# A change to a kernel

A Trainium2 kernel in Tile. Each change is traced through the code before it is run; then its result is given, and at the end why.

## The inputs

From the reference program:

~~~python
kernel_name = 'mk_prb_d2_jaxref_r8_1bbb47'
~~~

The reference program's inputs, by name, type and shape:

~~~text
L0_attn_x: float32 [2, 1024, 256]
L0_attn_Wq: float32 [256, 256]
L0_attn_bq: float32 [256]
L0_attn_Wk: float32 [256, 64]
L0_attn_bk: float32 [64]
L0_attn_Wv: float32 [256, 64]
L0_attn_bv: float32 [64]
L0_attn_Wo: float32 [256, 256]
L0_attn_bo: float32 [256]
L0_ffn_w_gating: float32 [2, 256, 1024]
L0_ffn_w_linear: float32 [1024, 256]
L1_attn_wq: float32 [256, 256]
L1_attn_wk: float32 [256, 256]
L1_attn_wv: float32 [256, 256]
L1_attn_wo: float32 [256, 256]
L1_attn_inv_freq: float32 [8]
L1_ffn_w_gate_up: float32 [2048, 256]
L1_ffn_w_proj: float32 [256, 1024]
~~~

## The kernel

This version passes the check below. Parts that the changes do not touch are left out, as marked.

~~~python
from contextlib import ExitStack
import concourse.bass as bass
import concourse.tile as tile
from concourse import mybir
from concourse.masks import make_identity
from concourse._compat import with_exitstack
F32 = mybir.dt.float32
BF = mybir.dt.bfloat16
I32 = mybir.dt.int32
U16 = mybir.dt.uint16
AF = mybir.ActivationFunctionType
ALU = mybir.AluOpType
AX = mybir.AxisListType
PSUM = bass.MemoryType.PSUM
P = 128
NB = 2
T = 1024
D = 256
NT = NB * T // P
HID = 1024
NHC = HID // P
NH0, KV0, HD0 = 32, 8, 8
MAIN = [(0, 0), (0, 1), (1, 0), (1, 1), (0, 2), (2, 0)]
REST = [(48, 1, 2), (56, 2, 1), (112, 2, 2)]
NMAIN = len(MAIN) * HD0
AUG = 120
ROWS = AUG + 3
NEG = -1e30
RATE = 540.0
LEAD = 20
LN_EPS = 1e-5
RMS_EPS = 2.0**-23
# ... lines 33 to 35 left out
def two_layers(ctx: ExitStack, tc: tile.TileContext, a: dict, out: bass.AP):
    nc = tc.nc
    cp = ctx.enter_context(tc.tile_pool(name="const", bufs=1))
    x_flat = a["x"].rearrange("b t d -> (b t) d")
    xs = []
    for i in range(NT):
        x_i = cp.tile([P, D], F32, tag=f"x{i}", name=f"x{i}")
        nc.sync.dma_start(out=x_i, in_=x_flat[i * P : (i + 1) * P, :])
        xs.append(x_i)
    xnT = [cp.tile([P, 2, 512], F32, tag=f"xnT{n}", name=f"xnT{n}") for n in range(4)]
    ident = cp.tile([P, P], F32, tag="ident", name="ident")
    make_identity(nc, ident)
    ident_bf = cp.tile([P, P], BF, tag="ident_bf", name="ident_bf")
    nc.vector.tensor_copy(ident_bf, ident)
    mask_q = cp.tile([P, P], BF, tag="mask_q", name="mask_q")
    mask_k = cp.tile([P, P], BF, tag="mask_k", name="mask_k")
    for m, sign in ((mask_q, 1), (mask_k, -1)):
        nc.gpsimd.memset(m, 0.0)
        nc.gpsimd.affine_select(
            out=m, in_=m, compare_op=ALU.is_ge, fill=NEG, base=0, pattern=[[-sign, P]], channel_multiplier=sign
        )
    groups = cp.tile([P, P], BF, tag="groups", name="groups")
# ... lines 58 to 60 left out
    ones = cp.tile([P, 1], F32, tag="ones", name="ones")
    nc.vector.memset(ones, 1.0)
    rope = cp.tile([P, 2, T], F32, tag="rope", name="rope")
    bo_bc = cp.tile([P, D], F32, tag="bo", name="bo_bc")
    bv_bc = cp.tile([P, 64], F32, tag="bv", name="bv_bc")
    bq = cp.tile([P, 2, 2], F32, tag="bq", name="bq")
    bk = cp.tile([64, 2], F32, tag="bk", name="bk")
    def load_small():
        nc.sync.dma_start(out=rope, in_=a["rope0"])
        nc.sync.dma_start(out=bo_bc, in_=a["bo"][None, :].to_broadcast([P, D]))
        nc.sync.dma_start(out=bv_bc, in_=a["bv"][None, :].to_broadcast([P, 64]))
        nc.sync.dma_start(out=bq, in_=a["bq"])
        nc.sync.dma_start(out=bk, in_=a["bk"])
    def load_weights(names):
        w = []
        for name in names:
            n = a[name].shape[1]
            t = cp.tile([P, 2, n], F32, tag=name, name=name)
            nc.sync.dma_start(out=t, in_=a[name].rearrange("(k p) n -> p k n", p=P))
            w.append(t)
        return w
    wgu = cp.tile([P, 2, 2 * HID], F32, tag="wgu", name="wgu")
    wp = cp.tile([P, NHC, D], F32, tag="wp", name="wp")
    def rsqrt(pool, src, n, eps, name):
        v = pool.tile([P, n], F32, tag="rs_v", name=f"rs_v{name}")
        s = pool.tile([P, n], F32, tag="rs_s", name=f"rs_s{name}")
        y = pool.tile([P, n], F32, tag="rs_y", name=f"rs_y{name}")
        nc.vector.tensor_scalar(v, src, eps, None, ALU.add)
        nc.scalar.activation(s, v, AF.Sqrt)
        nc.vector.reciprocal(y, s)
        nc.vector.tensor_mul(s, y, y)
        nc.vector.tensor_mul(s, s, v)
        nc.vector.tensor_scalar(s, s, -0.5, 1.5, ALU.mult, ALU.add)
        nc.vector.tensor_mul(y, y, s)
        return y
    def layernorm(L):
        with tc.tile_pool(name=f"ln{L}", bufs=3) as lp, tc.tile_pool(name=f"ln{L}ps", bufs=4, space=PSUM) as pp:
            for b in range(NB):
                mv = lp.tile([P, 8, 2], F32, tag="mv", name=f"mv{L}_{b}")
                for i in range(8):
                    st = lp.tile([P, 6], F32, tag="st", name=f"st{L}_{b}_{i}")
# ... lines 102 to 104 left out
                for c in range(2):
                    ps = [pp.tile([P, 512], F32, tag="t", name=f"lnt{L}_{b}_{c}_{k}") for k in range(2)]
                    for i in range(4):
                        n = 4 * c + i
                        xn = lp.tile([P, D], F32, tag="xn", name=f"xn{L}_{b}_{n}")
# ... lines 110 to 116 left out
    def e4m3(pool, dst, src, n, check, name):
        wide = src.dtype == F32
        e = pool.tile([P, n], I32 if wide else U16, tag="e4_e", name=f"e4e{name}")
# ... lines 120 to 124 left out
        s = pool.tile([P, n], F32, tag="e4_s", name=f"e4s{name}")
        nc.gpsimd.tensor_tensor(s, src, m, ALU.add)
        nc.vector.tensor_tensor(dst, s, m, ALU.subtract)
        if check:
            y = pool.tile([P, n], BF, tag="e4_y", name=f"e4y{name}")
            nc.vector.tensor_scalar(y, dst, E4_BIG, None, ALU.mult)
            nc.vector.scalar_tensor_tensor(dst, y, 0.0, dst, ALU.mult, ALU.add)
    def ffn0():
        with ExitStack() as es:
            wpool = es.enter_context(tc.tile_pool(name="f0w", bufs=1))
            pool = es.enter_context(tc.tile_pool(name="f0", bufs=2))
            ps_gu = es.enter_context(tc.tile_pool(name="f0gu", bufs=3, space=PSUM))
            ps_o = es.enter_context(tc.tile_pool(name="f0o", bufs=2, space=PSUM))
            wg = wpool.tile([P, 2, 2, HID], BF, tag="wg", name="wg")
            wl = wpool.tile([P, NHC, D], BF, tag="wl", name="wl")
            for g in range(2):
                for k in range(2):
                    st = pool.tile([P, HID], F32, tag="wst", name=f"wgst{g}{k}", bufs=3)
                    nc.gpsimd.dma_start(out=st, in_=a["w_gating"][g, k * P : (k + 1) * P, :])
                    e4m3(pool, wg[:, g, k, :], st, HID, True, f"wg{g}{k}")
            for h in range(2):
                st = pool.tile([P, HID], F32, tag="wst", name=f"wlst{h}", bufs=3)
# ... lines 147 to 151 left out
            for n in range(4):
                xq = pool.tile([P, 2, 512], BF, tag="xq", name=f"xq{n}")
# ... lines 154 to 156 left out
                act = pool.tile([P, NHC, 512], BF, tag="act", name=f"act{n}")
                for h2 in range(NHC // 2):
                    nm = f"{n}_{h2}"
                    y = []
                    for g in range(2):
                        ps = ps_gu.tile([P, 2, 512], F32, tag="gu", name=f"gu{nm}_{g}")
# ... lines 163 to 172 left out
                        yb = pool.tile([P, 1024], BF, tag=f"y{g}", name=f"y{nm}_{g}")
# ... lines 174 to 176 left out
                    w1 = pool.tile([P, 1024], BF, tag="w1", name=f"w1{nm}")
                    w2 = pool.tile([P, 1024], BF, tag="w2", name=f"w2{nm}")
# ... lines 179 to 195 left out
                for i in range(4):
                    po = ps_o.tile([P, D], F32, tag="o", name=f"f0o{n}_{i}")
# ... lines 198 to 205 left out
                    ob = pool.tile([P, D], BF, tag="ob", name=f"ob{n}_{i}")
# ... lines 207 to 210 left out
    def ternary(pool, psp, dst, src, name):
        w = pool.tile([P, 512], BF, tag="tw", name=f"tw{name}", bufs=1)
        nc.gpsimd.dma_start(out=w if len(src.shape) == 2 else w.rearrange("p (c d) -> p c d", d=D), in_=src)
        m = pool.tile([P, 512], BF, tag="tm", name=f"tm{name}", bufs=1)
        nc.vector.tensor_scalar(m.bitcast(U16), w.bitcast(U16), 0x7FFF, None, ALU.bitwise_and)
        ps = psp.tile([P, 512], F32, tag="t", name=f"tps{name}")
        nc.tensor.matmul(ps, groups, m, start=True, stop=True)
        s = pool.tile([P, 512], BF, tag="ts", name=f"ts{name}", bufs=1)
        nc.vector.tensor_scalar(s, ps, 1.0 / 64.0, TERN_MIN, ALU.mult, ALU.max)
        lo = pool.tile([P, 512], BF, tag="tl", name=f"tl{name}", bufs=1)
# ... lines 221 to 242 left out
    def rope_tables():
        f = cp.tile([P, 8], F32, tag="r_f", name="r_f")
        nc.sync.dma_start(out=f, in_=a["inv_freq"][None, :].to_broadcast([P, 8]))
        ti = cp.tile([P, 8], I32, tag="r_ti", name="r_ti")
        nc.gpsimd.iota(ti, pattern=[[P, 8]], base=0, channel_multiplier=1)
        t = cp.tile([P, 8], F32, tag="r_t", name="r_t")
        nc.vector.tensor_copy(t, ti)
        ang = cp.tile([P, 8, 8], F32, tag="r_ang", name="r_ang")
# ... lines 251 to 253 left out
        turns = cp.tile([P, 2, 64], F32, tag="r_turns", name="r_turns")
        r = cp.tile([P, 2, 64], F32, tag="r_r", name="r_r")
# ... lines 256 to 267 left out
        cs = cp.tile([P, 2, 8, 8], F32, tag="r_cs", name="r_cs")
        sc = cp.tile([P, 2, 8, 8], F32, tag="r_sc", name="r_sc")
# ... lines 270 to 273 left out
    def layer1(w, cs, sc):
        wqk, wv, wo = w
        NH, HD = 16, 16
        with ExitStack() as es:
            pool = es.enter_context(tc.tile_pool(name="l1", bufs=2))
            ps_gu = es.enter_context(tc.tile_pool(name="l1gu", bufs=2, space=PSUM))
            ps_m = es.enter_context(tc.tile_pool(name="l1m", bufs=4, space=PSUM))
            def attend(i, oT):
                n, c = divmod(i, 4)
                lhs = [xnT[n][:, k, c * P : (c + 1) * P] for k in range(2)]
                pqk = ps_m.tile([P, 512], F32, tag="m", name=f"pqk{i}")
                pv = ps_m.tile([P, D], F32, tag="m", name=f"pv{i}")
# ... lines 286 to 288 left out
                v = pool.tile([P, D], F32, tag="v", name=f"v1_{i}")
# ... lines 290 to 292 left out
                qk = pool.tile(shape, F32, tag="qk", name=f"qk{i}")
                qk2 = pool.tile(shape, F32, tag="qk2", name=f"qk2_{i}")
# ... lines 295 to 304 left out
                prod = pool.tile(cube, F32, tag="prod", name=f"prod{i}", bufs=3)
# ... lines 306 to 311 left out
                s = pool.tile([P, NH, NH], F32, tag="s", name=f"s1_{i}")
                nc.vector.tensor_reduce(s, prod, AX.X, ALU.add)
                m = pool.tile([P, NH], F32, tag="m1", name=f"m1_{i}")
# ... lines 315 to 317 left out
                z = pool.tile([P, NH], F32, tag="z1", name=f"z1_{i}")
# ... lines 319 to 321 left out
                prod2 = pool.tile(cube, F32, tag="prod", name=f"prod2_{i}", bufs=3)
# ... lines 323 to 328 left out
                o = pool.tile([P, NH, HD], F32, tag="o1", name=f"o1_{i}")
                nc.vector.tensor_reduce(o, prod2, AX.X, ALU.add)
                pt = ps_m.tile([P, 2, P], F32, tag="m", name=f"pt{i}")
# ... lines 332 to 336 left out
            def ffn(n):
                h = pool.tile([P, NHC, 512], F32, tag="h", name=f"h{n}")
                ss = pool.tile([P, 512], F32, tag="ss", name=f"ss{n}")
                for hc in range(NHC):
                    nm = f"{n}_{hc}"
                    ps = ps_gu.tile([P, 2, 512], F32, tag="gu", name=f"f1gu{nm}")
# ... lines 343 to 354 left out
                    if hc:
                        sq = pool.tile([P, 512], F32, tag="sq", name=f"sq{nm}")
# ... lines 357 to 359 left out
                pss = ps_m.tile([P, 4], F32, tag="m", name=f"pss{n}")
                for i in range(4):
                    nc.tensor.matmul(pss[:, i : i + 1], ss[:, i * P : (i + 1) * P], ones, start=True, stop=True)
                ms = pool.tile([P, 4], F32, tag="ms", name=f"ms{n}")
                nc.vector.tensor_scalar(ms, pss, 1.0 / HID, None, ALU.mult)
                inv = rsqrt(pool, ms, 4, RMS_EPS, f"f1_{n}")
                for i in range(4):
                    po = ps_m.tile([P, D], F32, tag="m", name=f"f1o{n}_{i}")
# ... lines 368 to 373 left out
            for n in range(4):
                oT = pool.tile([P, 2, 512], F32, tag="oT", name=f"oT{n}")
# ... lines 376 to 378 left out
                for i in range(4):
                    po = ps_m.tile([P, D], F32, tag="m", name=f"a1o{n}_{i}")
                    for k in range(2):
                        nc.tensor.matmul(
                            po, oT[:, k, i * P : (i + 1) * P], wo[:, k, :], start=(k == 0), stop=(k == 1)
                        )
                    t = 4 * n + i
                    nc.vector.tensor_add(xs[t], xs[t], po)
                    nc.sync.dma_start(out=out[t // 8, (t % 8) * P : (t % 8 + 1) * P, :], in_=xs[t])
    def attention0(w, side):
        wq, wk, wv, wo = w
        scale = 1.0 / HD0**0.5
        with ExitStack() as es:
            pool = es.enter_context(tc.tile_pool(name="a0", bufs=2))
            es.enter_context(tc.manual_schedule(engines={mybir.EngineType.PE}))
            dram = es.enter_context(tc.tile_pool(name="a0d", bufs=2, space=bass.MemoryType.DRAM))
            ps_s = es.enter_context(tc.tile_pool(name="a0s", bufs=2, space=PSUM))
            ps_t = es.enter_context(tc.tile_pool(name="a0t", bufs=3, space=PSUM))
            ps_acc = es.enter_context(tc.tile_pool(name="a0acc", bufs=1, space=PSUM))
            units = side(pool, ps_t)
            kst, vst, qst, scratch = {}, {}, {}, {}
            qbuf = []
            for n in range(3):
                q = pool.tile([ROWS, NH0, 256], BF, tag=f"qst{n}", name=f"qst{n}", bufs=1)
                nc.gpsimd.memset(q[:112], 0.0)
                qbuf.append(q)
            def split(y, n, np_, name):
                parts = pool.tile([P, 3, 512], BF, tag="parts", name=f"pt{name}")
                nc.scalar.copy(parts[:np_, 0, :n], y)
                r = pool.tile([P, 512], F32, tag="rest", name=f"rest{name}", bufs=1)
                nc.gpsimd.tensor_tensor(r[:np_, :n], y, parts[:np_, 0, :n], ALU.subtract)
                nc.scalar.copy(parts[:np_, 1, :n], r[:np_, :n])
                nc.gpsimd.tensor_tensor(parts[:np_, 2, :n], r[:np_, :n], parts[:np_, 1, :n], ALU.subtract)
                return parts
            def project(weights, lo, m, width, bias, b, c, name):
                ps = ps_s.tile([P, 2, 512], F32, tag="s", name=f"{name}p")
                for e in range(2):
                    for k in range(2):
                        nc.tensor.matmul(
                            ps[:m, e, :],
                            weights[:, k, e * width + lo : e * width + lo + m],
                            xnT[2 * b + c][:, k, :],
                            start=(k == 0),
                            stop=(k == 1),
                        )
                cs = slice(c * 512, (c + 1) * 512)
                y = []
                for e in range(2):
                    t = pool.tile([P, 512], F32, tag=f"y{e}", name=f"{name}y{e}", bufs=1)
                    nc.vector.scalar_tensor_tensor(
                        t[:m], ps[:m, e, :], bias[:, e : e + 1], rope[:m, e, cs], ALU.add, ALU.mult
                    )
                    y.append(t[:m])
                nc.gpsimd.tensor_tensor(y[0], y[0], y[1], ALU.add)
                return split(y[0], 512, m, name)
            def prepare_k(b, c):
                if b not in kst:
                    kst[b] = pool.tile([ROWS, KV0, T], BF, tag="kst", name=f"kst{b}")
                    nc.gpsimd.memset(kst[b][96:], 1.0)
                parts = project(wk, 0, 64, 64, bk, b, c, f"k{b}{c}")
                scr = dram.tile([3, 64, 512], BF, tag="kscr", name=f"kscr{b}{c}")
                nc.sync.dma_start(out=scr.rearrange("a p t -> p a t"), in_=parts[:64])
                rows = [(at + HD0 * n, ka) for n, (_, ka) in enumerate(MAIN) for at in (0, 64)]
                for lo, ka in rows + [(lo, ka) for lo, _, ka in REST]:
                    nc.sync.dma_start(
                        out=kst[b][lo : lo + HD0, :, c * 512 : (c + 1) * 512],
                        in_=scr[ka].rearrange("(h d) t -> d h t", d=HD0),
                    )
            def prepare_q(b, c):
                scr = dram.tile([3, 256, 512], BF, tag="qscr", name=f"qscr{b}{c}")
                for u in range(2):
                    parts = project(wq, u * P, P, 256, bq[:, :, u], b, c, f"q{b}{c}{u}")
                    nc.sync.dma_start(out=scr[:, u * P : (u + 1) * P, :].rearrange("a p t -> p a t"), in_=parts)
                scratch[b, c] = scr
            def load_q(b, c):
                scr = scratch[b, c // 2]
                q = qbuf[(4 * b + (3 - c if b else c)) % 3]
                qst[b, c] = q
                t = slice(c % 2 * 256, c % 2 * 256 + 256)
                for n, (qa, _) in enumerate(MAIN):
                    for e in range(2):
                        lo = 64 * e + HD0 * n
                        nc.sync.dma_start(
                            out=q[lo : lo + HD0].rearrange("p (s e) t -> p e s t", e=2)[:, e],
                            in_=scr[qa, :, t].rearrange("(s e d) t -> e d s t", e=2, d=HD0)[e],
                        )
                for lo, qa, _ in REST:
                    nc.sync.dma_start(
                        out=q[lo : lo + HD0], in_=scr[qa, :, t].rearrange("(h d) t -> d h t", d=HD0)
                    )
            def prepare_v(b):
                v = pool.tile([P, 8, KV0, HD0 + 1], F32, tag="v", name=f"v0_{b}")
                nc.gpsimd.memset(v, 1.0)
                vst[b] = v
                for kt in range(8):
                    ps = ps_t.tile([P, KV0, HD0], F32, tag="t", name=f"vp0_{b}_{kt}")
                    for k in range(2):
                        nc.tensor.matmul(
                            ps.rearrange("p g d -> p (g d)"),
                            xnT[2 * b + kt // 4][:, k, (kt % 4) * P : (kt % 4 + 1) * P],
                            wv[:, k, :],
                            start=(k == 0),
                            stop=(k == 1),
                        )
                    nc.vector.tensor_tensor(
                        v[:, kt, :, 0:HD0], ps, bv_bc.rearrange("p (g d) -> p g d", d=HD0), ALU.add
                    )
            slot = 0
            later = []
            def after(slots, f):
                later.append((slot + slots, f))
            def tick():
                nonlocal slot
                slot += 1
                due = [f for at, f in later if at <= slot]
                later[:] = [x for x in later if x[0] > slot]
                for f in due:
                    f()
            mx = {}
            def max_unit(b, i, pairs, lo, width, part, masked):
                if (b, i) not in mx:
                    mx[b, i] = pool.tile([P, 2, NH0], F32, tag="mx", name=f"mx{b}{i}", bufs=3)
                at = i % 2 * P
                n = len(pairs)
                sc = ps_s.tile([P, 2, 512], F32, tag="s", name=f"m{b}{i}_{pairs[0]}_{part}")
                four = masked and width == P
                if four:
                    for e in range(2):
                        nc.tensor.matmul(
                            sc[:, e, :].rearrange("p (h k) -> p h k", h=4),
                            ident_bf,
                            mask_q[:, None, :].to_broadcast([P, 4, P]),
                            start=True,
                            stop=False,
                        )
                for s, p in enumerate(pairs):
                    for e in range(2):
                        rows = slice(64 * e, 64 * e + NMAIN)
                        nc.tensor.matmul(
                            sc[:, e, s * width : (s + 1) * width],
                            qst[b, i // 2][rows, 2 * p + e, at : at + P],
                            kst[b][rows, p // 2, lo : lo + width],
                            start=not four,
                            stop=s == n - 1 if four else not masked,
                        )
                    if masked and not four:
                        for e in range(2):
                            nc.tensor.matmul(
                                sc[:, e, (s + 1) * width - P : (s + 1) * width],
                                ident_bf,
                                mask_q,
                                start=False,
                                stop=True,
                            )
                nc.vector.tensor_reduce(
                    mx[b, i][:, part, 2 * pairs[0] : 2 * (pairs[0] + n)].rearrange("p (s e) -> p e s", e=2),
                    sc[:, :, : n * width].rearrange("p e (s k) -> p e s k", s=n),
                    AX.X,
                    ALU.max,
                    negate=True,
                )
            def take_max(b, i):
                m = mx.pop((b, i))
                parts = pool.tile([P, 3, NH0], BF, tag="mparts", name=f"mp{b}{i}")
                r = pool.tile([P, NH0], F32, tag="mrest", name=f"mr{b}{i}")
                if i > 3:
                    nc.vector.tensor_tensor(m[:, 0], m[:, 0], m[:, 1], ALU.min)
                nc.vector.tensor_copy(parts[:, 0], m[:, 0])
                nc.vector.tensor_tensor(r, m[:, 0], parts[:, 0], ALU.subtract)
                nc.vector.tensor_copy(parts[:, 1], r)
                nc.vector.tensor_tensor(parts[:, 2], r, parts[:, 1], ALU.subtract)
                after(4, lambda: turn_max(b, i, parts))
            def turn_max(b, i, parts):
                ps = ps_t.tile([P, P], BF, tag="t", name=f"mt{b}{i}")
                nc.tensor.transpose(ps[: 3 * NH0], parts.rearrange("p a h -> p (a h)"), ident_bf)
                mt = pool.tile([3 * NH0, P], BF, tag="mt", name=f"mts{b}{i}")
                nc.vector.tensor_copy(mt, ps[: 3 * NH0])
                at = i % 2 * P
                scr = dram.tile([3 * NH0, P], BF, tag="mscr", name=f"mscr{b}{i}")
                nc.sync.dma_start(out=scr, in_=mt)
                nc.sync.dma_start(
                    out=qst[b, i // 2][AUG : AUG + 3, :, at : at + P], in_=scr.rearrange("(a h) t -> a h t", a=3)
                )
            def max_units(b, i):
                if i > 3:
                    for p in range(16):
                        yield 1024, lambda p=p: max_unit(b, i, [p], 0, 512, 1, False)
                lo = 512 * (i // 4)
                width = (i % 4 + 1) * P
                n = (4, 2, 1, 1)[i % 4]
                for p in range(0, 16, n):
                    yield 2 * n * width, lambda p=p: max_unit(b, i, list(range(p, p + n)), lo, width, 0, True)
                yield 0, lambda: take_max(b, i)
            def weigh(b, i, g, j):
                at = i % 2 * P
                sc = ps_t.tile([P, 512], F32, tag="t", name=f"s{b}{i}_{g}_{j}")
                nc.tensor.matmul(
                    sc,
                    kst[b][:, g, j * P : (j + 1) * P],
                    qst[b, i // 2][:, 4 * g : 4 * g + 4, at : at + P],
                    start=True,
                    stop=j < i,
                )
                if j == i:
                    nc.tensor.matmul(
                        sc, ident_bf, mask_k[:, None, :].to_broadcast([P, 4, P]), start=False, stop=True
                    )
                p = pool.tile([P, 512], F32, tag="p", name=f"p{b}{i}_{g}_{j}", bufs=7)
                nc.scalar.activation(p, sc, AF.Exp, scale=scale)
                return p
            out_rows = {}
            def gather(b, i, G, j, ps):
                for s in range(4):
                    nc.tensor.matmul(
                        acc[32 * s : 32 * s + HD0 + 1, :],
                        vst[b][:, j, 4 * G + s, :],
                        ps[s],
                        start=(j == 0),
                        stop=(j == i),
                    )
                if j == i:
                    o = pool.tile([P, 512], F32, tag="o", name=f"o{b}{i}{G}", bufs=1)
                    nc.scalar.copy(o, acc)
                    after(3, lambda: normalise(b, i, G, o))
            def normalise(b, i, G, o):
                ps = ps_t.tile([P, 4, 4, 32], F32, tag="t", name=f"ot{b}{i}{G}")
                for h in range(4):
                    nc.tensor.transpose(
                        ps[:, h].rearrange("p s c -> p (s c)"), o[:, h * P : (h + 1) * P], ident
                    )
                z = pool.tile([P, 4, 4, 1], F32, tag="z", name=f"z{b}{i}{G}")
                nc.vector.reciprocal(z, ps[:, :, :, HD0 : HD0 + 1])
                if G == 0:
                    out_rows[b, i] = pool.tile([P, D], F32, tag="att", name=f"att{b}{i}")
                to = out_rows[b, i][:, G * P : (G + 1) * P].rearrange("p (s h d) -> p h s d", s=4, h=4)
                nc.vector.tensor_tensor(to, ps[:, :, :, 0:HD0], z.to_broadcast([P, 4, 4, HD0]), ALU.mult)
                if G == 1:
                    after(5, lambda: turn_rows(b, i))
            def turn_rows(b, i):
                rows = out_rows.pop((b, i))
                ps = ps_t.tile([P, 2, P], F32, tag="t", name=f"at{b}{i}")
                for k in range(2):
                    nc.tensor.transpose(ps[:, k, :], rows[:, k * P : (k + 1) * P], ident)
                oT = pool.tile([P, 2, P], F32, tag="oT", name=f"oT0_{b}{i}")
                nc.vector.tensor_copy(oT, ps)
                after(4, lambda: output(b, i, oT))
            def output(b, i, oT):
                po = ps_t.tile([P, D], F32, tag="t", name=f"ao{b}{i}")
                for k in range(2):
                    nc.tensor.matmul(po, oT[:, k, :], wo[:, k, :], start=(k == 0), stop=(k == 1))
                x_i = xs[8 * b + i]
                nc.vector.tensor_add(x_i, x_i, po)
# ... lines 631 to 639 left out
            maxima = []
            for n, (b, i) in enumerate(order):
                for cost, unit in max_units(b, i):
                    maxima.append((n, cost, unit))
# ... lines 644 to 651 left out
            acc = ps_acc.tile([P, 512], F32, tag="acc", name="acc0")
            nc.vector.memset(acc, 0.0)
            at = 0
            credit = 0.0
            done_at = {}
            def advance():
                nonlocal at, credit
                n, cost, unit = maxima[at]
                for f in extra.pop(n, ()):
                    f()
                unit()
                at += 1
                credit -= cost
                if cost == 0:
                    done_at[n] = slot
                    if (u := next(units, None)) is not None:
                        u()
            def one_slot():
                nonlocal credit
                credit = min(credit + RATE, 2048.0)
                while at < len(maxima) and credit > 0 and order[maxima[at][0]] in loaded:
                    advance()
                tick()
            group, waiting = [], None
            loaded = {(0, i) for i in range(6)}
            for n, (b, i) in enumerate(order):
                if n in stacks:
                    lb, lc = stacks[n]
                    load_q(lb, lc)
                    loaded |= {(lb, 2 * lc), (lb, 2 * lc + 1)}
                while n not in done_at or slot < done_at[n] + LEAD:
                    one_slot()
                for G in range(2):
                    for j in range(i + 1):
                        for s in range(4):
                            one_slot()
                            group.append(weigh(b, i, 4 * G + s, j))
                            if s == 2 and waiting:
                                gather(*waiting)
                        waiting = (b, i, G, j, group)
                        group = []
            gather(*waiting)
            while later:
                tick()
            for unit in units:
                unit()
    load_small()
    w0 = load_weights(("wq0", "wk0", "wv0", "wo0"))
    layernorm(0)
    ffn0()
# ... lines 702 to 706 left out
def _bf(v):
    import ml_dtypes
    import numpy as np
    return float(np.float32(v).astype(ml_dtypes.bfloat16))
PI = 3.141592653589793
PI_DOWN = 3.1415925
ROUND = 1.5 * 2.0**23
TWO_PI = (6.28125, 0.0019350051879882812, 3.0199159819567e-07)
GELU_C0 = _bf((2.0 / PI) ** 0.5)
GELU_C1 = _bf(0.044715)
TERN_MIN = _bf(1e-8)
def _arrays(inputs):
    import numpy as np
    x = {k: np.asarray(v) for k, v in inputs.items()}
    f32 = np.float32
    def turned(v):
        return v.reshape(*v.shape[:-1], -1, 2)[..., ::-1].reshape(v.shape)
    freq = (f32(1.0) / f32(10000.0) ** (np.arange(0, 8, 2, dtype=f32) / f32(8))).astype(f32)
    ang = np.arange(T, dtype=f32)[None, :] * freq[(np.arange(P) % 8) // 2][:, None]
    sign = np.where(np.arange(P) % 2, f32(1), f32(-1))[:, None]
    rope0 = np.stack([np.cos(ang), sign * np.sin(ang)], 1).astype(f32)
    bq, bk = x["L0_attn_bq"], x["L0_attn_bk"]
    return {
        "x": x["L0_attn_x"],
        "rope0": rope0,
        "wq0": np.concatenate([x["L0_attn_Wq"], turned(x["L0_attn_Wq"])], 1),
        "wk0": np.concatenate([x["L0_attn_Wk"], turned(x["L0_attn_Wk"])], 1),
        "wv0": x["L0_attn_Wv"],
        "wo0": x["L0_attn_Wo"],
        "bq": np.stack([bq, turned(bq)]).reshape(2, 2, P).transpose(2, 0, 1),
        "bk": np.stack([bk, turned(bk)]).T,
        "bv": x["L0_attn_bv"],
        "bo": x["L0_attn_bo"],
        "w_gating": x["L0_ffn_w_gating"],
        "w_linear": x["L0_ffn_w_linear"],
        "wqk1": np.concatenate([x["L1_attn_wq"].T, x["L1_attn_wk"].T], 1),
        "wv1": x["L1_attn_wv"].T,
        "wo1": x["L1_attn_wo"].T,
# ... lines 745 to 748 left out
def kernel(**inputs):
# ... lines 750 to 754 left out
    for name, v in _arrays(inputs).items():
        v = _np.ascontiguousarray(v)
        arrays[f"in_{name}"] = v
        aps[name] = nc.dram_tensor(f"in_{name}", v.shape, mybir.dt.from_np(v.dtype), kind="ExternalInput").ap()
    out = nc.dram_tensor("out_0", (NB, T, D), F32, kind="ExternalOutput").ap()
# ... lines 760 to 764 left out
~~~

## The check

Each version is built for the chip and then run in the instruction-level simulator with its race detector on. The run must end, and the outputs must be finite and agree with the reference within bounds. A version can fail by a data race, a semaphore race, a deadlock, NaN or inf, wrong values, a read of memory that it has not written, or a refusal by the build. The simulator fills memory that was never written with NaN and refuses most reads of bytes that still belong to an earlier tile. Tile gives a tile its slot at its first write; tiles of one tag take their slots in the order in which the code first writes them, while other ready work may be reordered; a deadlock over slots is found when the kernel is built.

## Change 1, to the kernel above

~~~diff
--- before.py
+++ after.py
@@ -20,14 +20,14 @@
 HID = 1024
 NHC = HID // P
 NH0, KV0, HD0 = 32, 8, 8
-MAIN = [(0, 0), (0, 1), (1, 0), (1, 1), (0, 2), (2, 0)]
-REST = [(48, 1, 2), (56, 2, 1), (112, 2, 2)]
-NMAIN = len(MAIN) * HD0
-AUG = 120
-ROWS = AUG + 3
+MAIN = [(0, 0), (0, 1), (1, 0), (1, 1), (0, 2), (2, 0), (1, 2), (2, 1)]
+LAST = (2, 2)
+HALF = 64
+AUG = HD0
+EXTRA = AUG + 3
 NEG = -1e30
-RATE = 540.0
-LEAD = 20
+RATE = 1080.0
+LEAD = 10
 LN_EPS = 1e-5
 RMS_EPS = 2.0**-23
 E4_MIN = 2.0**-6
@@ -47,13 +47,27 @@
     make_identity(nc, ident)
     ident_bf = cp.tile([P, P], BF, tag="ident_bf", name="ident_bf")
     nc.vector.tensor_copy(ident_bf, ident)
-    mask_q = cp.tile([P, P], BF, tag="mask_q", name="mask_q")
-    mask_k = cp.tile([P, P], BF, tag="mask_k", name="mask_k")
-    for m, sign in ((mask_q, 1), (mask_k, -1)):
+    both = {}
+    for name, op, fill, sign in (
+        ("ident_h", ALU.not_equal, 1.0, 1),
+        ("mask_q", ALU.is_ge, NEG, 1),
+        ("mask_k", ALU.is_ge, NEG, -1),
+    ):
+        m = both[name] = cp.tile([P, 2, P], BF, tag=name, name=name)
         nc.gpsimd.memset(m, 0.0)
-        nc.gpsimd.affine_select(
-            out=m, in_=m, compare_op=ALU.is_ge, fill=NEG, base=0, pattern=[[-sign, P]], channel_multiplier=sign
-        )
+        for e in range(2):
+            for t in range(2):
+                part = m[HALF * e : HALF * e + HALF, t, :]
+                nc.gpsimd.affine_select(
+                    out=part,
+                    in_=part,
+                    compare_op=op,
+                    fill=fill,
+                    base=sign * HALF * t,
+                    pattern=[[-sign, P]],
+                    channel_multiplier=sign,
+                )
+    ident_h, mask_q, mask_k = both.values()
     groups = cp.tile([P, P], BF, tag="groups", name="groups")
     nc.vector.memset(groups, 0.0)
     nc.vector.memset(groups[0:64, 0:64], 1.0)
@@ -397,11 +411,6 @@
             ps_acc = es.enter_context(tc.tile_pool(name="a0acc", bufs=1, space=PSUM))
             units = side(pool, ps_t)
             kst, vst, qst, scratch = {}, {}, {}, {}
-            qbuf = []
-            for n in range(3):
-                q = pool.tile([ROWS, NH0, 256], BF, tag=f"qst{n}", name=f"qst{n}", bufs=1)
-                nc.gpsimd.memset(q[:112], 0.0)
-                qbuf.append(q)
             def split(y, n, np_, name):
                 parts = pool.tile([P, 3, 512], BF, tag="parts", name=f"pt{name}")
                 nc.scalar.copy(parts[:np_, 0, :n], y)
@@ -433,17 +442,20 @@
                 return split(y[0], 512, m, name)
             def prepare_k(b, c):
                 if b not in kst:
-                    kst[b] = pool.tile([ROWS, KV0, T], BF, tag="kst", name=f"kst{b}")
-                    nc.gpsimd.memset(kst[b][96:], 1.0)
+                    kst[b] = [
+                        pool.tile([P, KV0 // 2, T], BF, tag=f"k{n}", name=f"k{n}_{b}") for n in ("main", "last")
+                    ]
+                    nc.gpsimd.memset(kst[b][1], 1.0)
                 parts = project(wk, 0, 64, 64, bk, b, c, f"k{b}{c}")
                 scr = dram.tile([3, 64, 512], BF, tag="kscr", name=f"kscr{b}{c}")
                 nc.sync.dma_start(out=scr.rearrange("a p t -> p a t"), in_=parts[:64])
-                rows = [(at + HD0 * n, ka) for n, (_, ka) in enumerate(MAIN) for at in (0, 64)]
-                for lo, ka in rows + [(lo, ka) for lo, _, ka in REST]:
-                    nc.sync.dma_start(
-                        out=kst[b][lo : lo + HD0, :, c * 512 : (c + 1) * 512],
-                        in_=scr[ka].rearrange("(h d) t -> d h t", d=HD0),
-                    )
+                for e in range(2):
+                    for n, (_, ka) in enumerate(MAIN + [LAST]):
+                        lo = HALF * e + HD0 * (n % 8)
+                        nc.sync.dma_start(
+                            out=kst[b][n // 8][lo : lo + HD0, :, c * 512 : (c + 1) * 512],
+                            in_=scr[ka, 32 * e : 32 * e + 32].rearrange("(h d) t -> d h t", d=HD0),
+                        )
             def prepare_q(b, c):
                 scr = dram.tile([3, 256, 512], BF, tag="qscr", name=f"qscr{b}{c}")
                 for u in range(2):
@@ -452,20 +464,18 @@
                 scratch[b, c] = scr
             def load_q(b, c):
                 scr = scratch[b, c // 2]
-                q = qbuf[(4 * b + (3 - c if b else c)) % 3]
-                qst[b, c] = q
+                qst[b, c] = [
+                    pool.tile([P, NH0 // 2, 256], BF, tag=f"q{n}", name=f"q{n}_{b}{c}", bufs=3)
+                    for n in ("main", "last")
+                ]
                 t = slice(c % 2 * 256, c % 2 * 256 + 256)
-                for n, (qa, _) in enumerate(MAIN):
-                    for e in range(2):
-                        lo = 64 * e + HD0 * n
+                for e in range(2):
+                    for n, (qa, _) in enumerate(MAIN + [LAST]):
+                        lo = HALF * e + HD0 * (n % 8)
                         nc.sync.dma_start(
-                            out=q[lo : lo + HD0].rearrange("p (s e) t -> p e s t", e=2)[:, e],
-                            in_=scr[qa, :, t].rearrange("(s e d) t -> e d s t", e=2, d=HD0)[e],
-                        )
-                for lo, qa, _ in REST:
-                    nc.sync.dma_start(
-                        out=q[lo : lo + HD0], in_=scr[qa, :, t].rearrange("(h d) t -> d h t", d=HD0)
-                    )
+                            out=qst[b, c][n // 8][lo : lo + HD0],
+                            in_=scr[qa, P * e : P * e + P, t].rearrange("(h d) t -> d h t", d=HD0),
+                        )
             def prepare_v(b):
                 v = pool.tile([P, 8, KV0, HD0 + 1], F32, tag="v", name=f"v0_{b}")
                 nc.gpsimd.memset(v, 1.0)
@@ -494,71 +504,71 @@
                 later[:] = [x for x in later if x[0] > slot]
                 for f in due:
                     f()
+            def add_mask(out, mask, start, stop):
+                for t in range(2):
+                    for e in range(2):
+                        rows = slice(HALF * e, HALF * e + HALF)
+                        rhs = mask[rows, t, :]
+                        if len(out[e].shape) == 3:
+                            rhs = rhs[:, None, :].to_broadcast([HALF, 4, P])
+                        nc.tensor.matmul(
+                            out[e], ident_h[rows, t, :], rhs, start=start and t == 0, stop=stop and t == 1
+                        )
             mx = {}
             def max_unit(b, i, pairs, lo, width, part, masked):
                 if (b, i) not in mx:
-                    mx[b, i] = pool.tile([P, 2, NH0], F32, tag="mx", name=f"mx{b}{i}", bufs=3)
+                    mx[b, i] = pool.tile([P, 2, 2, NH0 // 2], F32, tag="mx", name=f"mx{b}{i}", bufs=3)
                 at = i % 2 * P
                 n = len(pairs)
                 sc = ps_s.tile([P, 2, 512], F32, tag="s", name=f"m{b}{i}_{pairs[0]}_{part}")
                 four = masked and width == P
                 if four:
-                    for e in range(2):
-                        nc.tensor.matmul(
-                            sc[:, e, :].rearrange("p (h k) -> p h k", h=4),
-                            ident_bf,
-                            mask_q[:, None, :].to_broadcast([P, 4, P]),
-                            start=True,
-                            stop=False,
-                        )
+                    add_mask([sc[:, e, :].rearrange("p (h k) -> p h k", h=4) for e in range(2)], mask_q, True, False)
                 for s, p in enumerate(pairs):
                     for e in range(2):
-                        rows = slice(64 * e, 64 * e + NMAIN)
+                        rows = slice(HALF * e, HALF * e + HALF)
                         nc.tensor.matmul(
                             sc[:, e, s * width : (s + 1) * width],
-                            qst[b, i // 2][rows, 2 * p + e, at : at + P],
-                            kst[b][rows, p // 2, lo : lo + width],
+                            qst[b, i // 2][0][rows, p, at : at + P],
+                            kst[b][0][rows, p // 4, lo : lo + width],
                             start=not four,
                             stop=s == n - 1 if four else not masked,
                         )
                     if masked and not four:
-                        for e in range(2):
-                            nc.tensor.matmul(
-                                sc[:, e, (s + 1) * width - P : (s + 1) * width],
-                                ident_bf,
-                                mask_q,
-                                start=False,
-                                stop=True,
-                            )
+                        end = (s + 1) * width
+                        add_mask([sc[:, e, end - P : end] for e in range(2)], mask_q, False, True)
                 nc.vector.tensor_reduce(
-                    mx[b, i][:, part, 2 * pairs[0] : 2 * (pairs[0] + n)].rearrange("p (s e) -> p e s", e=2),
+                    mx[b, i][:, part, :, pairs[0] : pairs[0] + n],
                     sc[:, :, : n * width].rearrange("p e (s k) -> p e s k", s=n),
                     AX.X,
                     ALU.max,
                     negate=True,
                 )
             def take_max(b, i):
-                m = mx.pop((b, i))
-                parts = pool.tile([P, 3, NH0], BF, tag="mparts", name=f"mp{b}{i}")
+                both = mx.pop((b, i))
+                m = both[:, 0].rearrange("p e n -> p (e n)")
+                parts = pool.tile([P, 3, NH0], BF, tag="mparts", name=f"mp{b}{i}", bufs=1)
                 r = pool.tile([P, NH0], F32, tag="mrest", name=f"mr{b}{i}")
                 if i > 3:
-                    nc.vector.tensor_tensor(m[:, 0], m[:, 0], m[:, 1], ALU.min)
-                nc.vector.tensor_copy(parts[:, 0], m[:, 0])
-                nc.vector.tensor_tensor(r, m[:, 0], parts[:, 0], ALU.subtract)
+                    nc.vector.tensor_tensor(both[:, 0], both[:, 0], both[:, 1], ALU.min)
+                nc.vector.tensor_copy(parts[:, 0], m)
+                nc.vector.tensor_tensor(r, m, parts[:, 0], ALU.subtract)
                 nc.vector.tensor_copy(parts[:, 1], r)
                 nc.vector.tensor_tensor(parts[:, 2], r, parts[:, 1], ALU.subtract)
-                after(4, lambda: turn_max(b, i, parts))
+                after(2, lambda: turn_max(b, i, parts))
             def turn_max(b, i, parts):
                 ps = ps_t.tile([P, P], BF, tag="t", name=f"mt{b}{i}")
                 nc.tensor.transpose(ps[: 3 * NH0], parts.rearrange("p a h -> p (a h)"), ident_bf)
-                mt = pool.tile([3 * NH0, P], BF, tag="mt", name=f"mts{b}{i}")
+                mt = pool.tile([3 * NH0, P], BF, tag="mt", name=f"mts{b}{i}", bufs=1)
                 nc.vector.tensor_copy(mt, ps[: 3 * NH0])
                 at = i % 2 * P
                 scr = dram.tile([3 * NH0, P], BF, tag="mscr", name=f"mscr{b}{i}")
                 nc.sync.dma_start(out=scr, in_=mt)
-                nc.sync.dma_start(
-                    out=qst[b, i // 2][AUG : AUG + 3, :, at : at + P], in_=scr.rearrange("(a h) t -> a h t", a=3)
-                )
+                for e in range(2):
+                    nc.sync.dma_start(
+                        out=qst[b, i // 2][1][HALF * e + AUG : HALF * e + AUG + 3, :, at : at + P],
+                        in_=scr.rearrange("(a e n) t -> e a n t", a=3, e=2)[e],
+                    )
             def max_units(b, i):
                 if i > 3:
                     for p in range(16):
@@ -569,23 +579,27 @@
                 for p in range(0, 16, n):
                     yield 2 * n * width, lambda p=p: max_unit(b, i, list(range(p, p + n)), lo, width, 0, True)
                 yield 0, lambda: take_max(b, i)
-            def weigh(b, i, g, j):
+            def weigh(b, i, u, j):
                 at = i % 2 * P
-                sc = ps_t.tile([P, 512], F32, tag="t", name=f"s{b}{i}_{g}_{j}")
-                nc.tensor.matmul(
-                    sc,
-                    kst[b][:, g, j * P : (j + 1) * P],
-                    qst[b, i // 2][:, 4 * g : 4 * g + 4, at : at + P],
-                    start=True,
-                    stop=j < i,
-                )
+                sc = [ps_t.tile([P, 512], F32, tag="t", name=f"s{b}{i}_{2 * u + e}_{j}") for e in range(2)]
+                for n, height in enumerate((HALF, EXTRA)):
+                    for e in range(2):
+                        rows = slice(HALF * e, HALF * e + height)
+                        nc.tensor.matmul(
+                            sc[e],
+                            kst[b][n][rows, u, j * P : (j + 1) * P],
+                            qst[b, i // 2][n][rows, 4 * u : 4 * u + 4, at : at + P],
+                            start=n == 0,
+                            stop=n == 1 and j < i,
+                        )
                 if j == i:
-                    nc.tensor.matmul(
-                        sc, ident_bf, mask_k[:, None, :].to_broadcast([P, 4, P]), start=False, stop=True
-                    )
-                p = pool.tile([P, 512], F32, tag="p", name=f"p{b}{i}_{g}_{j}", bufs=7)
-                nc.scalar.activation(p, sc, AF.Exp, scale=scale)
-                return p
+                    add_mask([x.rearrange("p (h q) -> p h q", h=4) for x in sc], mask_k, False, True)
+                ps = []
+                for e in range(2):
+                    p = pool.tile([P, 512], F32, tag="p", name=f"p{b}{i}_{2 * u + e}_{j}", bufs=7)
+                    nc.scalar.activation(p, sc[e], AF.Exp, scale=scale)
+                    ps.append(p)
+                return ps
             out_rows = {}
             def gather(b, i, G, j, ps):
                 for s in range(4):
@@ -599,7 +613,7 @@
                 if j == i:
                     o = pool.tile([P, 512], F32, tag="o", name=f"o{b}{i}{G}", bufs=1)
                     nc.scalar.copy(o, acc)
-                    after(3, lambda: normalise(b, i, G, o))
+                    after(2, lambda: normalise(b, i, G, o))
             def normalise(b, i, G, o):
                 ps = ps_t.tile([P, 4, 4, 32], F32, tag="t", name=f"ot{b}{i}{G}")
                 for h in range(4):
@@ -613,7 +627,7 @@
                 to = out_rows[b, i][:, G * P : (G + 1) * P].rearrange("p (s h d) -> p h s d", s=4, h=4)
                 nc.vector.tensor_tensor(to, ps[:, :, :, 0:HD0], z.to_broadcast([P, 4, 4, HD0]), ALU.mult)
                 if G == 1:
-                    after(5, lambda: turn_rows(b, i))
+                    after(3, lambda: turn_rows(b, i))
             def turn_rows(b, i):
                 rows = out_rows.pop((b, i))
                 ps = ps_t.tile([P, 2, P], F32, tag="t", name=f"at{b}{i}")
@@ -621,7 +635,7 @@
                     nc.tensor.transpose(ps[:, k, :], rows[:, k * P : (k + 1) * P], ident)
                 oT = pool.tile([P, 2, P], F32, tag="oT", name=f"oT0_{b}{i}")
                 nc.vector.tensor_copy(oT, ps)
-                after(4, lambda: output(b, i, oT))
+                after(2, lambda: output(b, i, oT))
             def output(b, i, oT):
                 po = ps_t.tile([P, D], F32, tag="t", name=f"ao{b}{i}")
                 for k in range(2):
@@ -668,7 +682,7 @@
                         u()
             def one_slot():
                 nonlocal credit
-                credit = min(credit + RATE, 2048.0)
+                credit = min(credit + RATE, 2.0 * RATE)
                 while at < len(maxima) and credit > 0 and order[maxima[at][0]] in loaded:
                     advance()
                 tick()
@@ -683,11 +697,11 @@
                     one_slot()
                 for G in range(2):
                     for j in range(i + 1):
-                        for s in range(4):
+                        for u in range(2):
                             one_slot()
-                            group.append(weigh(b, i, 4 * G + s, j))
-                            if s == 2 and waiting:
+                            if u and waiting:
                                 gather(*waiting)
+                            group += weigh(b, i, 2 * G + u, j)
                         waiting = (b, i, G, j, group)
                         group = []
             gather(*waiting)
@@ -719,18 +733,22 @@
     import numpy as np
     x = {k: np.asarray(v) for k, v in inputs.items()}
     f32 = np.float32
+    def halves(v, n):
+        v = v.reshape(*v.shape[:-1], 4, 2, n * 8)
+        return np.moveaxis(v, -2, -3).reshape(*v.shape[:-3], 64 * n)
     def turned(v):
         return v.reshape(*v.shape[:-1], -1, 2)[..., ::-1].reshape(v.shape)
     freq = (f32(1.0) / f32(10000.0) ** (np.arange(0, 8, 2, dtype=f32) / f32(8))).astype(f32)
     ang = np.arange(T, dtype=f32)[None, :] * freq[(np.arange(P) % 8) // 2][:, None]
     sign = np.where(np.arange(P) % 2, f32(1), f32(-1))[:, None]
     rope0 = np.stack([np.cos(ang), sign * np.sin(ang)], 1).astype(f32)
-    bq, bk = x["L0_attn_bq"], x["L0_attn_bk"]
+    wq, bq = halves(x["L0_attn_Wq"], 4), halves(x["L0_attn_bq"], 4)
+    wk, bk = halves(x["L0_attn_Wk"], 1), halves(x["L0_attn_bk"], 1)
     return {
         "x": x["L0_attn_x"],
         "rope0": rope0,
-        "wq0": np.concatenate([x["L0_attn_Wq"], turned(x["L0_attn_Wq"])], 1),
-        "wk0": np.concatenate([x["L0_attn_Wk"], turned(x["L0_attn_Wk"])], 1),
+        "wq0": np.concatenate([wq, turned(wq)], 1),
+        "wk0": np.concatenate([wk, turned(wk)], 1),
         "wv0": x["L0_attn_Wv"],
         "wo0": x["L0_attn_Wo"],
         "bq": np.stack([bq, turned(bq)]).reshape(2, 2, P).transpose(2, 0, 1),
~~~

### Trace

1. Hunks in order.
- Constants: `MAIN` has 8 pairs, `LAST=(2,2)`, `HALF=64`, `AUG=8`, `EXTRA=11`, `RATE=1080`, `LEAD=10`.
- Masks: `ident_h`, `mask_q`, `mask_k` become [128,2,128] bf16, with four `affine_select` calls each.
- `qbuf` and its memsets are removed.
- `prepare_k`: tags `kmain`, `klast` [128,4,1024] bf16, bufs 2; `klast` is set to 1.0.
- `load_q`: tags `qmain`, `qlast` [128,16,256], bufs 3, never memset.
- `add_mask` is new: four K=64 matmuls.
- `max_unit`: 64 rows per half; `mx` is [128,2,2,16].
- `take_max`, `turn_max`: `mparts` and `mt` get bufs 1; two DMAs write rows 8..10 and 72..74.
- `weigh`: two tiles of tag `t`, four matmuls, two `p` tiles.
- `after` delays shrink; the credit cap is 2160; the main loop runs `u` over 2, with `gather` before `weigh`.
- `_arrays`: `halves` permutes wq, bq, wk, bk.

2. Masks. With index i inside the 64-partition slice, the expression is `sign*64t + sign*i - sign*col`. `ident_h` is 1 where col = 64t+i, so as lhsT it puts rhs row i on output partition 64t+i. `mask_q` keeps 0 where 64t+i >= col, which is query >= key. `mask_k` keeps 0 where col >= 64t+i, again query >= key. This needs the channel index to count from the slice's first partition; the Trainium skill does not say this for `affine_select`. If it counted absolutely, e=1 would give wrong values. The code is consistent only with the relative reading, and this stays an open risk.

3. Head mapping. `halves(wk,1)` moves kv head g=2u+e to position (e,u). `halves(wq,4)` moves q head 4g+h to position 16e+4u+h. `scr[ka, 32e:32e+32]` gives kv index u on half e, and `scr[qa, 128e:128e+128]` gives q index 4u+h. `max_unit` pairs q index p with k index `p // 4`, which agrees. In the loop `weigh(b,i,2G+u,j)` returns e=0,1, so `group[s]` with s=2u+e holds kv head 2(2G+u)+e = 4G+s. That is `vst[...][4*G+s]` in `gather`; wv and wo stay in the original order. Rope depends on partition mod 8 and `turned` swaps pairs, and both survive a permutation of 8-blocks.

4. Written rows. `qmain` and `kmain`: n=0..7 covers rows 0..63 and 64..127. `qlast`: n=8 gives `lo = 64e`, rows 0..7 and 64..71; `turn_max` writes 8..10 and 72..74 for columns `at:at+P`. `weigh` reads rows 0..10 and 64..74 of the same columns. The unwritten rows 11..63 are never read, so the removed memsets are not needed. `klast` rows 8..10 hold 1.0 from the memset. `mx` flattens as (e n), transposes to rows (a e n), and `"(a e n) t -> e a n t"` reads it back in that order.

5. Is `turn_max` traced before `weigh` reads those rows? `take_max` runs at slot S=`done_at[n]` and books S+2. The `while` runs until the slot reaches S+10, so the writes come first in program order.

6. Operands. lhsT and rhs start at the same partition, 0 or 64, with K=64 or 11; the outputs span 128 partitions and at most 512 columns. The Trainium skill, "TensorE: Matmul & The Clock Gate", requires the row position to match the operands' start at 0/32/64/96, and it does here.

7. Row tiles and banks. The Trainium skill, "PSUM — Partial Sum Buffer", warns that different row tiles must not write one bank together. In `weigh`, `sc[0]` gets only rows 0.. and `sc[1]` only rows 64..; they are separate live tiles, so separate banks. `add_mask` sends `out[e]` rows `64e..` for both t. In `max_unit`, `sc[:, e]` is bank e and always takes half e; the former full-height mask matmul is gone. No bank mixes row tiles within a tile's life.

8. Written bits. Case four: t=0 `start=True` writes all 512 columns on all 128 partitions (zeros in 64..127), and t=1 and the four score matmuls accumulate. Case i%4=1, width 256: s=0 starts columns 0..255 and the mask adds onto 128..255; s=1 starts, clearing bits only, writes 256..511, and the mask adds onto 384..511. The data of s=0 is complete by then. In `weigh`, n=0 starts over 512 columns and the rest accumulate.

9. Tag `p`, 7 slots. At u=1 the waiting group holds 4 and u=0 holds 2, six in all. `gather` is issued before the next two are taken. At the next u=0, 4+2 = 6. Exp for the eighth tile waits on `gather` matmuls that stand earlier on PE, so no cycle forms.

10. Tag `t`, 3 banks. `weigh` takes two; each is freed by an Exp that needs only earlier PE work and a `p` slot. `normalise`, `turn_rows`, `output` and `turn_max` each write and read their tile within one call. Allocation waits therefore point backwards in program order. The lines of `ternary_units` are left out.

11. Tag `o`, bufs 1, `after(2)`. Block i=0, with slot s0 before it: G0 runs slots s0+1, s0+2. G1 u=1 reaches s0+4, gathers G0, writes `o`, and books `normalise` at s0+6. Where another block follows, the next `o` write comes at u=1 of the next block, after at least two more `one_slot` calls, whose second tick reaches s0+6 and runs `normalise` before `gather`. Where another block follows, the margin is at least zero and holds. `acc` is copied inside `gather` before the next `start`.

12. `mparts`, `mt`, bufs 1. Could a second `take_max` come before the first `turn_max`? `advance` at slot S books S+2; the ticks of this call and the next reach S+2, so a second `take_max` must fall in calls S or S+1. Credit over two calls is at most 2160+1080 = 3240, plus one unit's overshoot of 1024, 4264. The cheapest block costs 4×1024 = 4096, so test closely: the loop stops at credit <= 0. Starting from 2160, three units leave -912; adding 1080 gives 168; the fourth unit leaves -856 and the loop stops before the zero-cost `take_max`. It runs at S+2 or later, after `turn_max`.

13. q slots, bufs 3. The old ring index gave 0,1,2,0 for b=0 and, for b=1 with c=3,2,1,0, (4,5,6,7)%3 = 1,2,0,1, a rotation of three in load order. Pool tiles now rotate alike. A deadlock would need a load placed before a later reader of the tile it evicts; the old overwrite in place already ruled that out, except for `gather`, which reads no q. `order` and `stacks` are left out.

14. Space per partition. k: 2×2×8192 = 32768, as before. q: 2×3×8192 = 49152, as before. Masks rise from 512 to 1536 bytes, +1024; `mparts` saves 192 and `mt` 256. Growth is about 576 bytes; the total cannot be formed.

15. Weighing. No fault follows from the printed lines. The riskiest new access is the read of unmemset `qlast` rows 8..10 and 72..74, closed by `after(2, lambda: turn_max(...))` against `slot < done_at[n] + LEAD`. Remaining risks, in order of meeting: a space or slot refusal at build, a bank conflict flagged on K=11 against K=64 tiles, and the channel index of `affine_select`. The version is expected to pass.

Verdict before the run: it passes the check (chance of passing: 66 in 100).

### Result

The version passed the check. It also gave the right result on a Trainium2 chip.

## Why change 1 passed

A near version failed with a data race:

~~~text
PsumBankConflict: PSUM bank conflict (core 0): PE WRITE(m00_0_0_1456) and the earlier PE WRITE(m00_0_0_1456) both use PSUM bank 0, partitions 0-31, and nothing orders them: the earlier instruction is PE instruction #586 and engine PE is only synchronized with PE instructions through #580. PSUM collision: two Tensor Engine matmuls from different row tiles (stationary operands at SBUF partitions 0 and 64, tiling mode 64x128) write the same PSUM bank quadrant (partitions 0-127 and 0-127) without ordering. The PE array runs different row tiles of one tiling mode concurrently; on trn2 this is NRT error 1004 (PSUM_COLLISION) at 4 or more fp32 columns per matmul and silently wrong sums at 1-2 colum [cut]
~~~

From that version to this one (the hunks that bear on the fault; 2 others are left out):

~~~diff
--- before.py
+++ after.py
@@ -48,11 +48,25 @@
     ident_bf = cp.tile([P, P], BF, tag="ident_bf", name="ident_bf")
     nc.vector.tensor_copy(ident_bf, ident)
-    mask_q = cp.tile([P, P], BF, tag="mask_q", name="mask_q")
-    mask_k = cp.tile([P, P], BF, tag="mask_k", name="mask_k")
-    for m, sign in ((mask_q, 1), (mask_k, -1)):
+    both = {}
+    for name, op, fill, sign in (
+        ("ident_h", ALU.not_equal, 1.0, 1),
+        ("mask_q", ALU.is_ge, NEG, 1),
+        ("mask_k", ALU.is_ge, NEG, -1),
+    ):
+        m = both[name] = cp.tile([P, 2, P], BF, tag=name, name=name)
         nc.gpsimd.memset(m, 0.0)
-        nc.gpsimd.affine_select(
-            out=m, in_=m, compare_op=ALU.is_ge, fill=NEG, base=0, pattern=[[-sign, P]], channel_multiplier=sign
-        )
+        for e in range(2):
+            for t in range(2):
+                part = m[HALF * e : HALF * e + HALF, t, :]
+                nc.gpsimd.affine_select(
+                    out=part,
+                    in_=part,
+                    compare_op=op,
+                    fill=fill,
+                    base=sign * HALF * t,
+                    pattern=[[-sign, P]],
+                    channel_multiplier=sign,
+                )
+    ident_h, mask_q, mask_k = both.values()
     groups = cp.tile([P, P], BF, tag="groups", name="groups")
     nc.vector.memset(groups, 0.0)
@@ -494,10 +508,10 @@
                 for t in range(2):
                     for e in range(2):
-                        rows = slice(HALF * (e ^ t), HALF * (e ^ t) + HALF)
-                        rhs = mask[rows]
+                        rows = slice(HALF * e, HALF * e + HALF)
+                        rhs = mask[rows, t, :]
                         if len(out[e].shape) == 3:
                             rhs = rhs[:, None, :].to_broadcast([HALF, 4, P])
                         nc.tensor.matmul(
-                            out[e], ident_bf[rows, :], rhs, start=start and t == 0, stop=stop and t == 1
+                            out[e], ident_h[rows, t, :], rhs, start=start and t == 0, stop=stop and t == 1
                         )
             mx = {}
~~~

The weak place is `add_mask`. The kernel before added the masks with full-height matmuls; with scores and masks both taken from 64-row halves, the unordered matmuls into one bank must come from the same half. The Trainium skill, "PSUM — Partial Sum Buffer", states the rule: different row tiles may not write one bank at the same time, and doing so gave error 1004 at four or more fp32 columns. The message agrees.

The near version split one [128,128] identity and mask over both halves with `rows = slice(HALF * (e ^ t), HALF * (e ^ t) + HALF)`. So `out[0]` took rows from partition 0 at t=0 and from partition 64 at t=1. The message names tile `m00_0_0`, the first `max_unit` of b=0, i=0, bank 0, with stationary operands at partitions 0 and 64. The pair is likely those two mask matmuls, 512 columns each, with only queue order between them. Its behaviour on a chip: not run.

This version uses `rows = slice(HALF * e, HALF * e + HALF)` with `ident_h[rows, t, :]` and `mask[rows, t, :]`. The new [128,2,128] constants hold both 64-row pieces on each half, so t selects a free-dimension block instead of a row tile. The score matmuls in `max_unit` and `weigh` also send half e only to `sc[:, e]` or `sc[e]`.

The trace in hindsight. Step 7 decided it: "`add_mask` sends `out[e]` rows `64e..` for both t", the line the near version lacked. Step 15 ranked the `qlast` read as riskiest; the near run points to the row tiles instead.

The chip result settles step 2's doubt: `affine_select` counts channels from the slice's first partition. The build settles space and slots, and the detector flagged no K=11 against K=64 conflict.

Step 10 rested on the left-out `ternary_units`, step 13 on the left-out `order` and `stacks` and a guessed load order, and step 14 formed no total.

To carry over. When matmuls are cut into 64-row halves, list for each PSUM bank the start partition of every stationary operand that writes it, helper matmuls such as mask additions included. If nothing orders the writes, matmuls of one tiling mode must write each bank quadrant from one row tile only.
